# A change to a kernel

A Trainium2 kernel in raw Bass. Each change is traced through the code before it is run; then its result is given, and at the end why.

## The inputs

From the reference program:

~~~python
kernel_name = 'mk_prb_d4_jaxref_r8_53f7dc'
~~~

The reference program's inputs, by name, type and shape:

~~~text
L0_attn_x: float32 [2, 1024, 256]
L0_attn_W_in: float32 [1024, 256]
L0_attn_conv_w: float32 [512, 1, 4]
L0_attn_conv_b: float32 [512]
L0_attn_W_out: float32 [256, 512]
L0_attn_W_mlp1: float32 [1024, 256]
L0_attn_W_mlp2: float32 [256, 1024]
L0_ffn_base_w: float32 [256, 256]
L0_ffn_base_b: float32 [256]
L0_ffn_router_w: float32 [8, 256]
L0_ffn_router_b: float32 [8]
L0_ffn_lora_A: float32 [8, 256, 16]
L0_ffn_lora_B: float32 [8, 16, 256]
L1_attn_w_dq: float32 [192, 256]
L1_attn_w_uq: float32 [256, 192]
L1_attn_w_dkv: float32 [64, 256]
L1_attn_w_ukv: float32 [512, 64]
L1_attn_w_out: float32 [256, 256]
L1_ffn_lut: float32 [16]
L1_ffn_gate_idx: int32 [688, 256]
L1_ffn_up_idx: int32 [688, 256]
L1_ffn_down_idx: int32 [256, 688]
L2_attn_w_qkv: float32 [768, 256]
L2_attn_w_proj: float32 [256, 256]
L2_attn_b_proj: float32 [256]
L2_ffn_router_w: float32 [8, 256]
L2_ffn_w1: float32 [1024, 256]
L2_ffn_b1: float32 [1024]
L2_ffn_w2: float32 [256, 1024]
L2_ffn_b2: float32 [256]
L3_attn_q_w: float32 [256, 256]
L3_attn_k_w: float32 [256, 256]
L3_attn_v_w: float32 [256, 256]
L3_attn_g_w: float32 [256, 256]
L3_attn_out_w: float32 [256, 256]
L3_attn_fc1_w: float32 [256, 1024]
L3_attn_fc1_b: float32 [1024]
L3_attn_fc2_w: float32 [1024, 256]
L3_attn_fc2_b: float32 [256]
L3_attn_retn_norm_w: float32 [256]
L3_attn_final_norm_w: float32 [256]
L3_ffn_w_gate_up: float32 [2048, 256]
L3_ffn_w_proj: float32 [256, 1024]
~~~

## The kernel

This version passes the check below. Parts that the changes do not touch are left out, as marked.

~~~python
from contextlib import ExitStack
import concourse.bass as bass
from concourse import mybir
F32 = mybir.dt.float32
F32R = mybir.dt.float32r
BF16 = mybir.dt.bfloat16
U32 = mybir.dt.uint32
ALU = mybir.AluOpType
ACT = mybir.ActivationFunctionType
AX = mybir.AxisListType
P = 128
BATCH, SEQ, DIM = 2, 1024, 256
TOKENS = BATCH * SEQ
TILES = TOKENS // P
CHUNK = 512
CHUNKS = TOKENS // CHUNK
TPC = CHUNK // P
KD = DIM // P
# ... lines 19 to 21 left out
    def __init__(self, sem, per, by=1):
        self.sem, self.per, self.by = sem, per, by
    def at(self, turn, k=None):
        value = self.by * (self.per * turn + (self.per if k is None else k))
        return max(value, 0) if isinstance(value, int) else value
# ... lines 27 to 30 left out
        self.hi, self.lo = hi, lo
# ... lines 32 to 34 left out
    pe.matmul(out, stationary.hi, moving.hi, start=start, stop=False)
    pe.matmul(out, stationary.hi, moving.lo, start=False, stop=False)
    return pe.matmul(out, stationary.lo, moving.hi, start=False, stop=stop)
def build_layer0(nc, g, ins):
    DI, MLP, R, TAPS = 512, 1024, 16, 4
    NI, NM = DI // P, MLP // P
# ... lines 41 to 43 left out
    LAYER = "l0_"
    def sig(name, per, by=1):
        return Signal(sems(LAYER + name), per, by)
    sb = g.pool.alloc
# ... lines 48 to 58 left out
    xn = sb("xn", [P, TPC, DIM], F32)
    h = sb("h", [P, TPC, DIM], F32)
    x2 = sb("x2", [P, TPC, DIM], F32)
    xsum = sb("xsum", [P, TPC, DIM], F32)
    xnT = g.pool.split("xnT", [P, KD, CHUNK])
    hT = g.pool.split("hT", [P, KD, CHUNK])
# ... lines 65 to 86 left out
    weights = g.Weights(LAYER, [
# ... lines 88 to 91 left out
    consts_in = sig("consts_in", 4, 16)
    moments = sig("moments", 2 * TPC)
    scales = sig("scales", 6)
    normed = sig("normed", TPC)
    h_done = sig("h_done", TPC)
    tr_full = sig("tr_full", 7)
    tr_hi = sig("tr_hi", 7)
    tr_free = sig("tr_free", 7)
    fm_full = sig("fm_full", 2 * NI + NM)
    fm_act = sig("fm_act", 2 * NI + NM)
    fm_dve = sig("fm_dve", NM)
# ... lines 103 to 119 left out
    h2_done = sig("h2_done", TPC)
    xsum_done = sig("xsum_done", 2)
    TR = [bank[0], bank[1]]
# ... lines 123 to 129 stand in the diff
            for dst, name in ((conv_w, "L0_conv_w"), (conv_b, "L0_conv_b")):
                sp.dma_start(dst[:], ins[name]).then_inc(consts_in.sem, 16)
            for dst, name in ((base_b, "L0_ffn_base_b"), (router_b, "L0_ffn_router_b")):
                sp.dma_start(dst[:], ins[name].partition_broadcast(P)).then_inc(consts_in.sem, 16)
        def tensor(pe):
            def transpose_tiles(c, k, src, f, ready):
                pe.wait_ge(ready.sem, ready.at(c))
                pe.wait_ge(tr_free.sem, tr_free.at(c, k - 1))
                for t in range(TPC):
                    i = pe.transpose(TR[(7 * c + k) % 2][:, t * P:(t + 1) * P], src[:, t, f * P:(f + 1) * P], ident[:])
                i.then_inc(tr_full.sem, 1)
# ... lines 141 to 148 left out
            def wait_fm_free(eng, n):
# ... lines 150 to 152 left out
                else:
# ... lines 154 to 166 stand in the diff
                    pe.wait_ge(lg_done.sem, lg_done.at(c, p))
                    for q in range(2):
                        t = 2 * p + q
                        for f in range(KD):
                            m = product(pe, MID[:, q * 136:(q + 1) * 136], xnT[:, f, t * P:(t + 1) * P],
                                        w_ra[:, f, :], start=f == 0, stop=f == KD - 1)
                    m.then_inc(mid_full.sem, 1)
                weights.ready(pe, "out")
# ... lines 175 to 185 left out
                pe.wait_ge(tr_free.sem, tr_free.at(c, MID_T - 1))
                for t in range(TPC):
                    m = pe.transpose(TR[(7 * c + MID_T) % 2][:, t * P:(t + 1) * P], mid[:, t, :], ident[:])
                m.then_inc(tr_full.sem, 1)
                for f in range(KD):
                    transpose_tiles(c, H2_T + f, h, f, h2_done)
                pe.wait_ge(tr_free.sem, tr_free.at(c))
                weights.ready(pe, "lb")
                for j in range(NM):
                    feature_major(c, 2 * NI + j, w_m1, j, h2T, KD)
                for p in range(2):
# ... lines 197 to 199 left out
                    for q in range(2):
# ... lines 201 to 203 left out
                        for f in range(KD):
                            product(pe, out, xnT[:, f, tok], w_base[:, f, :], start=f == 0, stop=False)
                        product(pe, out, midT[:, tok], w_lb[:, :], start=False, stop=False)
                        for i in range(NM):
                            m = product(pe, out, hid[:, i, tok], w_m2[:, i, :], start=False, stop=i == NM - 1)
                    m.then_inc(tm_full.sem, 1)
        def scalar(act):
            def high(c, k, dst):
                act.wait_ge(tr_full.sem, tr_full.at(c, k + 1))
                act.activation(dst, TR[(7 * c + k) % 2][:], ACT.Copy).then_inc(tr_hi.sem, 1)
            for c in range(CHUNKS):
# ... lines 215 to 222 stand in the diff
                    act.wait_ge(y_done.sem, y_done.at(c - 1))
                act.wait_ge(halo_done.sem, halo_done.at(c))
                for j in range(2 * NI):
                    act.wait_ge(fm_full.sem, fm_full.at(c, j + 1))
# ... lines 227 to 232 stand in the diff
                    act.wait_ge(mid_full.sem, mid_full.at(c, p + 1))
# ... lines 234 to 243 left out
                high(c, MID_T, midT.hi[:, :])
                for f in range(KD):
                    high(c, H2_T + f, h2T.hi[:, f, :])
                for j in range(NM):
                    k = 2 * NI + j
# ... lines 249 to 261 stand in the diff
                    dve.bn_stats(stats[:, t, :], x[:, c * TPC + t, :]).then_inc(moments.sem, 1)
# ... lines 263 to 276 stand in the diff
                    dve.memset(xp[:, :, 0:HALO], 0.0).then_inc(halo_done.sem, 1)
                dve.wait_ge(halo_done.sem, halo_done.at(c))
                for tap in range(TAPS):
                    for j in range(NI):
                        src = xp[:, j, tap:tap + CHUNK]
# ... lines 282 to 333 left out
                for p in range(2):
                    dve.wait_ge(tm_full.sem, tm_full.at(c, p + 1))
                    dve.tensor_tensor(x2[:, 2 * p:2 * p + 2, :], TM[p][:].rearrange("p (q n) -> p q n", q=2),
                                      xn[:, 2 * p:2 * p + 2, :], ALU.add).then_inc(tm_free.sem, 1)
# ... lines 338 to 341 left out
                    dve.wait_ge(scales2.sem, scales2.at(c - 1))
# ... lines 343 to 353 stand in the diff
                        .then_inc(fm_dve.sem, 1)
                for p in range(2):
                    dve.wait_ge(tm_full.sem, tm_full.at(c, 3 + p))
                    dve.wait_ge(xsum_done.sem, xsum_done.at(c))
                    dve.tensor_tensor(x[:, c * TPC + 2 * p:c * TPC + 2 * p + 2, :],
# ... lines 359 to 366 stand in the diff
                n = [0]
# ... lines 368 to 377 left out
                if c:
                    pool.wait_ge(tr_full.sem, tr_full.at(c - 1))
                for t in range(TPC):
# ... lines 381 to 386 stand in the diff
                    pool.wait_ge(y_hi.sem, y_hi.at(c, j + 1))
# ... lines 388 to 408 left out
                pool.wait_ge(tr_full.sem, tr_full.at(c, H_T + 2))
                for t in range(TPC):
                    pool.tensor_scalar(h[:, t, :], x2[:, t, :], sc2[:, 0, t:t + 1], None, ALU.mult)\
                        .then_inc(h2_done.sem, 1)
# ... lines 413 to 415 left out
                pool.tensor_tensor(xsum[:], x[:, T0:T0 + TPC, :], x2[:], ALU.add).then_inc(xsum_done.sem, 1)
# ... lines 417 to 422 stand in the diff
        self.g = g
        self.xn = g.pool.alloc("xn", [P, TPC, DIM], F32)
# ... lines 425 to 429 left out
        self.normed = sig("normed", TPC)
    def moments_of(self, dve, c):
        if c:
            dve.wait_ge(self.scales.sem, self.scales.at(c - 1))
        for t in range(TPC):
            dve.bn_stats(self.stats[:, t, :], self.g.x[:, c * TPC + t, :]).then_inc(self.moments.sem, 1)
        for t in range(TPC):
            dve.wait_ge(self.moments.sem, self.moments.at(c, t + 1))
            dve.bn_aggr(self.mv[:, t, :], self.stats[:, t, :]).then_inc(self.moments.sem, 1)
    def scale(self, pool, c):
        pool.wait_ge(self.moments.sem, self.moments.at(c))
        if c:
            pool.wait_ge(self.normed.sem, self.normed.at(c - 1))
        pool.tensor_scalar(self.sc[:, 0, :], self.mv[:, :, 1], LN_EPS, None, ALU.add).then_inc(self.scales.sem, 1)
        pool.wait_ge(self.scales.sem, self.scales.at(c, 1))
        pool.tensor_tensor(self.sc[:, 1, :], self.sc[:, 0, :], self.g.minus_half[:, 0:TPC], ALU.pow)\
            .then_inc(self.scales.sem, 1)
    def normalise(self, dve, c):
        dve.wait_ge(self.scales.sem, self.scales.at(c))
        for t in range(TPC):
            dve.tensor_scalar(self.xn[:, t, :], self.g.x[:, c * TPC + t, :], self.mv[:, t, 0:1],
                              self.sc[:, 1, t:t + 1], ALU.subtract, ALU.mult).then_inc(self.normed.sem, 1)
def build_layer1(nc, g, ins):
    HEADS, HD, QC, KVC, INTER, LUT = 16, 16, 192, 64, 688, 16
    QH = QC // 2
    NF = -(-INTER // P)
# ... lines 456 to 460 left out
    SCALE = HD ** -0.5
    x, ident, bank = g.x, g.ident, g.bank
    sb, split = g.pool.alloc, g.pool.split
# ... lines 464 to 477 left out
    norm = Norm(g, sig)
    xn = norm.xn
    xnT = split("xnT", [P, KD, CHUNK])
# ... lines 481 to 508 left out
    weights = g.Weights("l1_", [
# ... lines 510 to 521 left out
    tr_full = sig("tr_full", KD)
    tr_hi = sig("tr_hi", KD)
    tr_free = sig("tr_free", KD)
# ... lines 525 to 572 left out
    def head_place(h):
# ... lines 574 to 585 stand in the diff
                if grp >= 2:
# ... lines 587 to 613 left out
        def tensor(pe):
# ... lines 615 to 624 left out
            def project(c):
                if c == 2:
                    pe.wait_ge(res_free.sem, res_free.at(0))
                pe.wait_ge(norm.normed.sem, norm.normed.at(c))
                for f in range(KD):
                    pe.wait_ge(tr_free.sem, tr_free.at(c, f))
                    for t in range(TPC):
                        m = pe.transpose(TR[f][:, t * P:(t + 1) * P], xn[:, t, f * P:(f + 1) * P], ident[:])
                    m.then_inc(tr_full.sem, 1)
                pe.wait_ge(tr_free.sem, tr_free.at(c))
# ... lines 635 to 777 left out
        def scalar(act):
            def high(c, u, n, dst, src):
                act.wait_ge(fm_full.sem, fm_full.at(c, u + 1))
                act.activation(dst, src, ACT.Copy).then_inc(fm_act.sem, 1)
            def project(c):
                for f in range(KD):
                    act.wait_ge(tr_full.sem, tr_full.at(c, f + 1))
                    if c:
                        act.wait_ge(tm_full.sem, tm_full.at(c - 1))
                    act.activation(xnT.hi[:, f, :], TR[f][:], ACT.Copy).then_inc(tr_hi.sem, 1)
# ... lines 788 to 814 left out
            def attend(b):
                G0 = GROUPS * b
                for G in range(G0, G0 + GROUPS):
                    for s in range(STEPS + 1):
                        if s < STEPS:
                            Q, j, first = steps()[s]
                            for head in range(GROUP):
# ... lines 822 to 824 left out
                                act.activation(pt[:, (s % 2) * GROUP + head, first:], ST[n % 3][:, first:], ACT.Exp,
                                               scale=SCALE).then_inc(st_free.sem, 1)
# ... lines 827 to 843 left out
        def vector(dve):
            dve.tensor_copy(ident16[:], ident[:]).then_inc(prep.sem, 1)
            dve.tensor_copy(masks[:], g.masks[:]).then_inc(prep.sem, 1)
# ... lines 847 to 852 stand in the diff
                if n:
# ... lines 854 to 856 left out
                for i in range(LUT):
                    dve.wait_ge(added.sem, added.at(n, i - 1))
                    dve.tensor_scalar(picked[:, i % 2, 0:width], index_f[:, 0:width], float(i), lut[:, i:i + 1],
# ... lines 860 to 873 stand in the diff
                    rows = QH if u < 2 else KVC if u == 2 else P
# ... lines 875 to 877 left out
                for j in range(NF):
                    width = P if j < NF - 1 else REST
                    u = NPROJ + 2 * j + 1
# ... lines 881 to 886 stand in the diff
                    dve.wait_ge(tm_full.sem, tm_full.at(c, 3 + p))
# ... lines 888 to 926 left out
            for b in range(BATCH):
                project(2 * b)
# ... lines 929 to 934 stand in the diff
                    pool.wait_ge(picked_done.sem, picked_done.at(n, i + 1))
# ... lines 936 to 940 left out
                    a.then_inc(added.sem, 1)
# ... lines 942 to 950 stand in the diff
# ... lines 951 to 953 left out
def build_layer2(nc, g, ins):
    HEADS, HD, MLP, TOP, CAPACITY = 8, 32, 1024, 2, 64
# ... lines 956 to 958 left out
    NM = MLP // P
    QT = SEQ // P
    x, ident, bank = g.x, g.ident, g.bank
    sb, split = g.pool.alloc, g.pool.split
# ... lines 963 to 969 left out
    w_2 = split("w_2", [P, NM, DIM])
    b_proj = sb("b_proj", [P, DIM], F32)
    b_1 = sb("b_1", [P, NM], F32)
    b_2 = sb("b_2", [P, DIM], F32)
    xnT = split("xnT", [P, KD, TOKENS])
    norm = Norm(g, sig)
    xn = norm.xn
    lg = sb("logits", [P, TILES, EXPERTS], F32)
    scale = sb("scale", [P, TILES], F32)
# ... lines 979 to 1004 left out
    weights = g.Weights("l2_", [
        ("q", w_q, ins["L2_w_q"]), ("kv", w_kv, ins["L2_w_kv"]), ("r", w_r, ins["L2_router"]),
        ("p", w_p, ins["L2_w_proj"]), ("1", w_1, ins["L2_w1"]), ("2", w_2, ins["L2_w2"])])
    consts_in = sig("consts_in", 5, 16)
    prep = sig("prep", 3)
    tr_full = sig("tr_full", KD)
    tr_hi = sig("tr_hi", KD)
    tr_free = sig("tr_free", KD)
# ... lines 1013 to 1046 left out
    class Programs:
        def sync(sp):
            sp.dma_start(block_mask[:], ins["L2_block_mask"]).then_inc(consts_in.sem, 16)
            sp.dma_start(b_1[:], ins["L2_b1"]).then_inc(consts_in.sem, 16)
            sp.dma_start(kept[:, 0, :, :].rearrange("p t e -> p (t e)"), ins["L2_tri"]).then_inc(consts_in.sem, 16)
            sp.dma_start(b_proj[:], ins["L2_b_proj"].partition_broadcast(P)).then_inc(consts_in.sem, 16)
            sp.dma_start(b_2[:], ins["L2_b2"].partition_broadcast(P)).then_inc(consts_in.sem, 16)
            weights.load(sp)
        def tensor(pe):
            def project(c):
                pe.wait_ge(norm.normed.sem, norm.normed.at(c))
# ... lines 1058 to 1326 left out
        def gpsimd(pool):
            weights.lows(pool)
            pool.wait_ge(consts_in.sem, consts_in.at(0))
            for c in range(CHUNKS):
                norm.scale(pool, c)
                pool.wait_ge(norm.normed.sem, norm.normed.at(c))
# ... lines 1333 to 1341 left out
def build_layer3(nc, g, ins):
    HEADS, HD, MLP, HID, GROUP = 16, 16, 1024, 1024, 64
# ... lines 1344 to 1346 left out
    NM, NH = MLP // P, HID // P
    QT = SEQ // P
    x, ident, bank = g.x, g.ident, g.bank
    sb, split = g.pool.alloc, g.pool.split
# ... lines 1351 to 1371 left out
    norm1, norm2, b_1 = const("norm1"), const("norm2"), const("b1")
    norm = Norm(g, sig)
    xn = norm.xn
    h = sb("h", [P, TPC, DIM], F32)
    x1 = xn
    hs = sb("rms_scale", [P, 5, TPC], F32)
# ... lines 1378 to 1380 left out
    xnT = split("xnT", [P, KD, CHUNK])
    hT = split("hT", [P, KD, CHUNK])
# ... lines 1383 to 1385 left out
    PIECE = 2 * DIM * 2
# ... lines 1387 to 1399 left out
    hid = split("hidden", [P, NM, CHUNK])
# ... lines 1401 to 1410 left out
    sgate = sb("sgate", [P, DIM], F32)
# ... lines 1412 to 1416 left out
    Sbd = sb("state_by_head", [P, KD, HPB * VW], F32)
# ... lines 1418 to 1424 stand in the diff
        ("2", w_2, ins["L3_w_fc2"])])
    GU_TILES, D_TILES = 2 * HID // P, KD
    pieces = [("gu", n) for n in range(GU_TILES * DIM // PIECE)] + [("d", n) for n in range(D_TILES * HID // PIECE)]
    consts_in = sig("consts_in", 2, 16)
# ... lines 1429 to 1433 left out
    t_out = sig("t_out", 2)
    prep = sig("prep", 3)
    TRU = 4 + 3 * TPC + 2
    tr_full = sig("tr_full", TRU)
    tr_act = sig("tr_act", TRU - TPC)
    tr_free = sig("tr_free", TRU)
    rms = sig("rms", 4)
    h_done = sig("h_done", TPC)
    h2_done = sig("h2_done", TPC)
# ... lines 1443 to 1447 left out
    vg_used = sig("vg_used", 2)
# ... lines 1449 to 1460 left out
    y_steps = sig("y_steps", 4)
    fm_full = sig("fm_full", 2 * NH + NM)
    fm_act = sig("fm_act", NH + NM)
    fm_dve = sig("fm_dve", NH)
    h_hi = sig("h_hi", NH + NM)
    h_lo = sig("h_lo", NH + NM)
# ... lines 1467 to 1471 left out
    xo_full = sig("xo_full", 1)
# ... lines 1473 to 1477 left out
# ... lines 1478 to 1484 stand in the diff
        return FM[(fm_full.per * c + u) % 2]
    def act_reads(k):
        if k < TILE_T:
            return k + 1
        if k >= H2_T:
            return TILE_T + 2 * TPC + k - H2_T + 1
        t, kind = divmod(k - TILE_T, 3)
        return TILE_T + 2 * t + (1 if kind == 0 else 2)
    def hid_pair(T, t):
        return range(2 * t, 2 * t + 2)
    class Programs:
        def sync(sp):
            sp.dma_start(consts[:], ins["L3_consts"]).then_inc(consts_in.sem, 16)
            sp.dma_start(b_2[:], ins["L3_fc2_b"].partition_broadcast(P)).then_inc(consts_in.sem, 16)
            for n, (kind, i) in enumerate(pieces):
# ... lines 1500 to 1503 left out
            sp.wait_ge(t_w16.sem, t_w16.at(len(pieces) - 1))
            weights.load(sp)
        def tensor(pe):
            pe.wait_ge(prep.sem, prep.at(0, 1))
            for n, (kind, i) in enumerate(pieces):
                pe.wait_ge(t_dve.sem, t_dve.at(n))
                for half in range(2):
                    pe.wait_ge(t_out.sem, t_out.at(n - 1, half + 1))
# ... lines 1512 to 1516 left out
            pe.wait_ge(t_out.sem, t_out.at(len(pieces) - 1))
            weights.ready(pe, "2")
            pe.wait_ge(prep.sem, prep.at(0))
            def transpose_tiles(c, k, src, f, ready):
                pe.wait_ge(ready.sem, ready.at(c))
                pe.wait_ge(tr_free.sem, tr_free.at(c, k - 1))
                for t in range(TPC):
                    i = pe.transpose(tr(c, k)[:, t * P:(t + 1) * P], src[:, t, f * P:(f + 1) * P], ident[:])
                i.then_inc(tr_full.sem, 1)
# ... lines 1526 to 1545 left out
            def retention(c, t):
# ... lines 1547 to 1564 left out
                pe.wait_ge(tr_free.sem, tr_free.at(c, k - 1))
                for b in range(4):
                    m = pe.transpose(tr(c, k)[:, b * P:(b + 1) * P], rk[:, b * P:(b + 1) * P], ident[:])
                m.then_inc(tr_full.sem, 1)
                pe.wait_ge(kd_done.sem, kd_done.at(T))
                pe.wait_ge(vg_used.sem, vg_used.at(T))
# ... lines 1571 to 1578 left out
                pe.wait_ge(tr_free.sem, tr_free.at(c, k + 1))
# ... lines 1580 to 1601 left out
                pe.wait_ge(tr_free.sem, tr_free.at(c, k))
                for b in range(4):
                    m = pe.transpose(tr(c, k + 1)[:, b * P:(b + 1) * P], oT[:, b * P:(b + 1) * P], ident[:])
                m.then_inc(tr_full.sem, 1)
            def retention_result(c, t):
                T = c * TPC + t
                k = TILE_T + 3 * t
                pe.wait_ge(y_steps.sem, y_steps.at(T))
                pe.wait_ge(tr_free.sem, tr_free.at(c, k + 1))
                for f in range(KD):
                    m = pe.transpose(tr(c, k + 2)[:, f * P:(f + 1) * P], y[:, f * P:(f + 1) * P], ident[:])
                m.then_inc(tr_full.sem, 1)
                pe.wait_ge(tr_free.sem, tr_free.at(c, k + 3))
                pe.wait_ge(at_used.sem, at_used.at(T))
                for f in range(KD):
                    m = product(pe, AT[0][:, 0:DIM], yT[:, f, :], w_o[:, f, :], start=f == 0, stop=f == KD - 1)
# ... lines 1618 to 1627 stand in the diff
                pe.wait_ge(x1_done.sem, x1_done.at(c * TPC + TPC - 1))
# ... lines 1629 to 1643 left out
                for f in range(KD):
                    transpose_tiles(c, H2_T + f, h, f, h2_done)
                pe.wait_ge(tr_free.sem, tr_free.at(c))
                for j in range(NM):
# ... lines 1648 to 1661 left out
        def scalar(act):
            for n, (kind, i) in enumerate(pieces):
# ... lines 1664 to 1667 left out
                for half in range(2):
                    act.wait_ge(t_full.sem, t_full.at(n, half + 1))
                    bank16 = FM[half].bitcast(BF16)[:, 0:4 * P]
                    if kind == "gu":
                        r = 4 * i + 2 * half
                        act.activation(w_gu[:, :, r * P:(r + 2) * P].rearrange("p f (r n) -> p r f n", r=2),
                                       bank16.rearrange("p (r f n) -> p r f n", r=2, f=KD), ACT.Copy).then_inc(t_out.sem, 1)
                    else:
                        act.activation(w_d[:, 4 * half:4 * half + 4, i * P:(i + 1) * P],
                                       bank16.rearrange("p (k n) -> p k n", k=4), ACT.Copy).then_inc(t_out.sem, 1)
# ... lines 1678 to 1685 left out
            def high(c, k, dst, width, scale=1.0):
                act.wait_ge(tr_full.sem, tr_full.at(c, k + 1))
                act.activation(dst, width, ACT.Copy, scale=scale).then_inc(tr_act.sem, 1)
            def result_high(c, t):
                k = TILE_T + 3 * t
                act.wait_ge(xo_full.sem, xo_full.at(c * TPC + t - 1))
                high(c, k + 2, yT.hi[:], tr(c, k + 2)[:, 0:DIM].rearrange("p (f n) -> p f n", f=KD))
            for c in range(CHUNKS):
# ... lines 1694 to 1702 stand in the diff
                    act.wait_ge(vg_full.sem, vg_full.at(T))
                    act.wait_ge(pv_done.sem, pv_done.at(T - 1))
                    act.activation(v[:, :, 0:HD], BB[:, 0:DIM].rearrange("p (h d) -> p h d", h=HEADS), ACT.Copy)\
                        .then_inc(vg_used.sem, 1)
                    hidden(c, 2 * t)
                    act.wait_ge(y_steps.sem, y_steps.at(T - 1))
                    act.activation(sgate[:], BB[:, DIM:], ACT.Silu).then_inc(vg_used.sem, 1)
                    if t:
                        result_high(c, t - 1)
                    high(c, k, kT[:], tr(c, k)[:, DIM:].rearrange("p (f n) -> p f n", f=KD))
# ... lines 1713 to 1715 left out
                    act.wait_ge(tr_free.sem, tr_free.at(c, k + 2))
                    act.wait_ge(xo_full.sem, xo_full.at(T - 1))
                    act.activation(osq[:], o[:], ACT.Square).then_inc(osq_done.sem, 1)
                result_high(c, TPC - 1)
                for f in range(KD):
                    high(c, H2_T + f, hT.hi[:, f, :], tr(c, H2_T + f)[:], norm2[:, f:f + 1])
                for j in range(NM):
# ... lines 1723 to 1725 left out
                    act.activation(hf[:, j % 2, :], fm(c, u)[:], ACT.Gelu_apprx_tanh, bias=b_1[:, j:j + 1])\
# ... lines 1727 to 1732 stand in the diff
                def raised(ins_):
# ... lines 1734 to 1760 left out
            dve.wait_ge(consts_in.sem, consts_in.at(0))
            weights.highs(dve)
            weights.ready(dve, "2")
            dve.wait_ge(t_out.sem, t_out.at(len(pieces) - 1))
            dve.memset(ones[:], 1.0).then_inc(prep.sem, 1)
            dve.memset(v[:, :, HD:VW], 1.0).then_inc(prep.sem, 1)
            def low(c, k, dst, src, scale=None):
                dve.wait_ge(tr_act.sem, tr_act.at(c, act_reads(k)))
                if scale is None:
                    i = dve.tensor_tensor(dst.lo, src, f32(dst.hi), ALU.subtract)
                else:
                    i = dve.scalar_tensor_tensor(out=dst.lo, in0=src, scalar=scale, in1=f32(dst.hi), op0=ALU.mult,
                                                 op1=ALU.subtract)
                i.then_inc(tr_free.sem, 1)
# ... lines 1775 to 1781 left out
            def retention(c, t):
# ... lines 1783 to 1789 left out
                if t:
                    dve.wait_ge(tr_full.sem, tr_full.at(c, k - 1))
                elif c:
                    dve.wait_ge(tr_full.sem, tr_full.at(c - 1, H2_T))
# ... lines 1794 to 1810 left out
                dve.tensor_tensor(qd[:], qT, q_decay[:], ALU.mult).then_inc(tr_free.sem, 1)
# ... lines 1812 to 1824 left out
                dve.wait_ge(tr_full.sem, tr_full.at(c, k + 2))
                heads = tr(c, k + 1)[:].rearrange("p (h w) -> p h w", w=VW)
# ... lines 1827 to 1837 left out
                dve.wait_ge(y_steps.sem, y_steps.at(T - 1))
                dve.tensor_tensor(o[:].rearrange("p (h d) -> p h d", h=HEADS), heads[:, :, 0:HD],
                                  sm[:, 3, :].unsqueeze(2).to_broadcast([P, HEADS, HD]), ALU.mult)\
                    .then_inc(tr_free.sem, 1)
                dve.wait_ge(osq_done.sem, osq_done.at(T))
                dve.tensor_reduce(sm[:, 4, :], osq[:].rearrange("p (h d) -> p h d", h=HEADS), AX.X, ALU.add)\
                    .then_inc(osum.sem, 1)
            def retention_result(c, t):
                T = c * TPC + t
                k = TILE_T + 3 * t
                low(c, k + 2, yT[:], tr(c, k + 2)[:, 0:DIM].rearrange("p (f n) -> p f n", f=KD))
# ... lines 1849 to 1863 stand in the diff
                for t in range(TPC):
                    dve.wait_ge(x1_done.sem, x1_done.at(c * TPC + t))
                    dve.bn_stats(st2[:, t, :], x1[:, t, :]).then_inc(x1_moments.sem, 1)
# ... lines 1867 to 1872 stand in the diff
                dve.wait_ge(inv_done.sem, inv_done.at(c))
                dve.wait_ge(xsum.sem, xsum.at(c))
                for p in range(2):
# ... lines 1876 to 1880 left out
                                                     scalar=inv[:, 1, t:t + 1], in1=rows, op0=ALU.mult, op1=ALU.add)
# ... lines 1882 to 1887 stand in the diff
                    dve.tensor_copy(hid.hi[:, j, :], hf[:, j % 2, :]).then_inc(h_hi.sem, 1)
                for p in range(2):
# ... lines 1890 to 1892 left out
                    dve.tensor_tensor(rows, (BA, BB)[p][:].rearrange("p (q n) -> p q n", q=2), rows, ALU.add)\
                        .then_inc(tm_free.sem, 1)
        def gpsimd(pool):
            pool.wait_ge(consts_in.sem, consts_in.at(0))
            weights.lows(pool)
            pool.wait_ge(t_out.sem, t_out.at(len(pieces) - 1))
            def hidden_low(c, k, j):
                pool.wait_ge(h_hi.sem, h_hi.at(c, k + 1))
                pool.tensor_tensor(hid.lo[:, j, :], hf[:, j % 2, :], f32(hid.hi[:, j, :]), ALU.subtract)\
                    .then_inc(h_lo.sem, 1)
# ... lines 1903 to 1913 left out
            def retention(c, t):
                T = c * TPC + t
                k = TILE_T + 3 * t
# ... lines 1917 to 1925 left out
                pool.wait_ge(tr_full.sem, tr_full.at(c, k - 2))
# ... lines 1927 to 1930 left out
                pool.tensor_tensor(kd[:].rearrange("p (h d) -> p h d", h=HEADS),
                                   rk[:, DIM:].rearrange("p (h d) -> p h d", h=HEADS),
                                   k_decay[:].unsqueeze(2).to_broadcast([P, HEADS, HD]), ALU.mult)\
# ... lines 1934 to 1951 stand in the diff
                pool.tensor_tensor(hs[:, 0, :], norm.mv[:, :, 1], rstd, ALU.mult).then_inc(rms.sem, 1)
# ... lines 1953 to 1959 left out
                if c:
                    pool.wait_ge(tr_full.sem, tr_full.at(c - 1))
# ... lines 1962 to 1967 stand in the diff
# ... lines 1968 to 1975 left out
                for t in range(TPC):
                    pool.tensor_scalar(h[:, t, :], x1[:, t, :], hs2[:, 3, t:t + 1], None, ALU.mult)\
                        .then_inc(h2_done.sem, 1)
# ... lines 1979 to 1981 left out
                pool.tensor_tensor(rows, rows, x1[:], ALU.add).then_inc(xsum.sem, 1)
# ... lines 1983 to 1988 stand in the diff
def l3_layout():
    qt = SEQ // P
    at, out = 0, []
    for name, n in (("cos", qt * 16), ("sin", qt * 16), ("row_scale", qt * 16), ("decay_mask", 16 * P),
                    ("q_decay", KD * P), ("k_decay", 16), ("tile_decay", KD), ("head_mask", 8), ("state_mask", 256),
                    ("norm1", KD), ("norm2", KD), ("b1", 8)):
# ... lines 1995 to 2035 left out
class Weights:
    def __init__(self, g, name, entries):
        self.stage = g.stage
        self.loaded = [g.sems(f"{name}stage_loaded{s}") for s in range(SLOTS)]
        self.high = g.sems(f"{name}weights_high")
        self.low = g.sems(f"{name}weights_low")
        self.pieces, self.last = [], {}
# ... lines 2043 to 2050 left out
    def load(self, sp):
        for n, (_, _, src, rows, width) in enumerate(self.pieces):
            if n >= SLOTS:
                sp.wait_ge(self.low, n - SLOTS + 1)
            sp.dma_start(self.stage[0:rows, n % SLOTS, 0:width], src).then_inc(self.loaded[n % SLOTS], 16)
    def highs(self, eng):
        for n, (hi, _, _, rows, width) in enumerate(self.pieces):
            eng.wait_ge(self.loaded[n % SLOTS], 16 * (n // SLOTS + 1))
            eng.tensor_copy(hi, self.stage[0:rows, n % SLOTS, 0:width]).then_inc(self.high, 1)
    def lows(self, eng):
        for n, (hi, lo, _, rows, width) in enumerate(self.pieces):
            eng.wait_ge(self.high, n + 1)
            eng.tensor_tensor(lo, self.stage[0:rows, n % SLOTS, 0:width], f32(hi), ALU.subtract)\
                .then_inc(self.low, 1)
    def ready(self, eng, key):
        eng.wait_ge(self.low, self.last[key])
# ... lines 2067 to 2079 left out
def build_program(nc, ins, out, stop_after=None):
    with ExitStack() as ctx:
# ... lines 2082 to 2092 left out
        g.x_in = Signal(g.sems("x_in"), CHUNKS, 16)
        g.consts_in = Signal(g.sems("consts_in"), 1, 16)
# ... lines 2095 to 2237 left out
    for name, (at, n) in L3_LAYOUT:
        consts[:, at:at + n] = table[name]
    d["L3_consts"] = consts
~~~

## The check

Each version is built for the chip and then run in the instruction-level simulator with its race detector on. The run must end, and the outputs must be finite and agree with the reference within bounds. A version can fail by a data race, a semaphore race, a deadlock, NaN or inf, wrong values, a read of memory that it has not written, or a refusal by the build. The simulator fills memory that was never written with NaN and refuses most reads of bytes that still belong to an earlier tile.

## Change 1, to the kernel above

~~~diff
--- before.py
+++ after.py
@@ -123,7 +123,7 @@
     FM = [bank[2], bank[3], bank[4]]
     MID = bank[5]
     TM = [bank[6], bank[7]]
-    XN_T, H_T, MID_T, H2_T = 0, 2, 4, 5
+    H_T, XN_T, MID_T, H2_T = 0, 2, 4, 5
     class Programs:
         def sync(sp):
             weights.load(sp)
@@ -154,13 +154,14 @@
                     eng.wait_ge(fm_dve.sem, fm_dve.at(c, k - 2 * NI + 1))
             for c in range(CHUNKS):
                 for f in range(KD):
-                    transpose_tiles(c, XN_T + f, xn, f, normed)
-                for f in range(KD):
                     transpose_tiles(c, H_T + f, h, f, h_done)
                 pe.wait_ge(tr_free.sem, tr_free.at(c, H_T + 2))
                 weights.ready(pe, "in")
                 for j in range(2 * NI):
                     feature_major(c, j, w_in, j, hT, KD)
+                    if j < KD:
+                        transpose_tiles(c, XN_T + j, xn, j, normed)
+                pe.wait_ge(tr_free.sem, tr_free.at(c, XN_T + 2))
                 weights.ready(pe, "ra")
                 for p in range(2):
                     pe.wait_ge(mid_act.sem, mid_act.at(c, p))
@@ -215,8 +216,6 @@
                 if c:
                     act.wait_ge(tm_full.sem, tm_full.at(c - 1))
                 for f in range(KD):
-                    high(c, XN_T + f, xnT.hi[:, f, :])
-                for f in range(KD):
                     high(c, H_T + f, hT.hi[:, f, :])
                 if c:
                     act.wait_ge(conv_done.sem, conv_done.at(c - 1))
@@ -227,6 +226,8 @@
                     n = fm_full.per * c + j
                     if j < NI:
                         act.activation(xp[:, j, HALO:], FM[n % 3][:], ACT.Copy).then_inc(fm_act.sem, 1)
+                        if j < KD:
+                            high(c, XN_T + j, xnT.hi[:, j, :])
                     else:
                         act.activation(zs[:, j - NI, :], FM[n % 3][:], ACT.Silu).then_inc(fm_act.sem, 1)
                 for p in range(2):
@@ -249,13 +250,11 @@
                     act.wait_ge(fm_full.sem, fm_full.at(c, k + 1))
                     act.activation(hid.hi[:, j, :], FM[(fm_full.per * c + k) % 3][:], ACT.Relu).then_inc(fm_act.sem, 1)
         def vector(dve):
-            weights.highs(dve)
-            dve.wait_ge(consts_in.sem, consts_in.at(0))
             dve.wait_ge(g.x_in.sem, g.x_in.at(0))
             def low(c, k, dst):
                 dve.wait_ge(tr_hi.sem, tr_hi.at(c, k + 1))
                 dve.tensor_tensor(dst.lo, TR[(7 * c + k) % 2][:], f32(dst.hi), ALU.subtract).then_inc(tr_free.sem, 1)
-            for c in range(CHUNKS):
+            def moments_of(c):
                 if c:
                     dve.wait_ge(scales.sem, scales.at(c - 1))
                 for t in range(TPC):
@@ -263,14 +262,22 @@
                 for t in range(TPC):
                     dve.wait_ge(moments.sem, moments.at(c, t + 1))
                     dve.bn_aggr(mv[:, t, :], stats[:, t, :]).then_inc(moments.sem, 1)
+            def normalise(c):
+                if c:
+                    dve.wait_ge(tr_full.sem, tr_full.at(c - 1))
                 dve.wait_ge(scales.sem, scales.at(c))
                 for t in range(TPC):
                     dve.tensor_scalar(xn[:, t, :], x[:, c * TPC + t, :], mv[:, t, 0:1], sc[:, 1, t:t + 1],
                                       ALU.subtract, ALU.mult).then_inc(normed.sem, 1)
+            moments_of(0)
+            normalise(0)
+            weights.highs(dve)
+            dve.wait_ge(consts_in.sem, consts_in.at(0))
+            for c in range(CHUNKS):
+                for f in range(KD):
+                    low(c, H_T + f, hT[:, f, :])
                 for f in range(KD):
                     low(c, XN_T + f, xnT[:, f, :])
-                for f in range(KD):
-                    low(c, H_T + f, hT[:, f, :])
                 if c * CHUNK % SEQ:
                     dve.tensor_copy(xp[:, :, 0:HALO], xp[:, :, CHUNK:CHUNK + HALO]).then_inc(halo_done.sem, 1)
                 else:
@@ -343,11 +350,15 @@
                 for t in range(TPC):
                     dve.wait_ge(moments2.sem, moments2.at(c, t + 1))
                     dve.bn_aggr(mv2[:, t, :], stats2[:, t, :]).then_inc(moments2.sem, 1)
+                if c + 1 < CHUNKS:
+                    moments_of(c + 1)
                 low(c, MID_T, midT[:])
                 for f in range(KD):
                     low(c, H2_T + f, h2T[:, f, :])
                 for j in range(NM):
                     k = 2 * NI + j
+                    if j == NM // 2 and c + 1 < CHUNKS:
+                        normalise(c + 1)
                     dve.wait_ge(fm_act.sem, fm_act.at(c, k + 1))
                     dve.scalar_tensor_tensor(out=hid.lo[:, j, :], in0=FM[(fm_full.per * c + k) % 3][:], scalar=0.0,
                                              in1=f32(hid.hi[:, j, :]), op0=ALU.max, op1=ALU.subtract)\
@@ -359,8 +370,7 @@
                                       TM[p][:].rearrange("p (q n) -> p q n", q=2),
                                       xsum[:, 2 * p:2 * p + 2, :], ALU.add).then_inc(tm_free.sem, 1)
         def gpsimd(pool):
-            weights.lows(pool)
-            for c in range(CHUNKS):
+            def scale(c):
                 pool.wait_ge(moments.sem, moments.at(c))
                 if c:
                     pool.wait_ge(normed.sem, normed.at(c - 1))
@@ -381,6 +391,9 @@
                     pool.wait_ge(normed.sem, normed.at(c, t + 1))
                     pool.tensor_scalar(h[:, t, :], xn[:, t, :], sc[:, 5, t:t + 1], None, ALU.mult)\
                         .then_inc(h_done.sem, 1)
+            scale(0)
+            weights.lows(pool)
+            for c in range(CHUNKS):
                 pool.wait_ge(gate_dve.sem, gate_dve.at(c, 2 * TPC + 1))
                 pool.tensor_tensor(gs[:, 1, :], g.euler[:, 0:TPC], gs[:, 0, :], ALU.pow).then_inc(gate_pow.sem, 1)
                 for j in range(NI):
@@ -417,6 +430,8 @@
                 pool.wait_ge(xsum_done.sem, xsum_done.at(c, 1))
                 pool.tensor_tensor(xsum[:], xsum[:], base_b[:].unsqueeze(1).to_broadcast([P, TPC, DIM]), ALU.add)\
                     .then_inc(xsum_done.sem, 1)
+                if c + 1 < CHUNKS:
+                    scale(c + 1)
     return Programs
 class Norm:
     def __init__(self, g, sig):
@@ -574,12 +589,12 @@
         return h // 8, HD * (h % 8)
     class Programs:
         def sync(sp):
+            weights.load(sp)
             sp.dma_start(lut[:], ins["L1_lut"].partition_broadcast(P)).then_inc(lut_in.sem, 16)
             for n, (_, src, width) in enumerate(ghosts):
                 if n:
                     sp.wait_ge(idx_f.sem, idx_f.at(n - 1))
                 sp.dma_start(index[:, 0:width], src).then_inc(idx_in.sem, 16)
-            weights.load(sp)
             sp.wait_ge(prep.sem, prep.at(0))
             def stack(G):
                 b, grp = divmod(G, GROUPS)
@@ -847,6 +862,9 @@
             dve.memset(v[:, :, :, HD:VW], 1.0).then_inc(prep.sem, 1)
             dve.wait_ge(prep.sem, prep.at(0, 3))
             dve.tensor_copy(one_row[:], v[0:1, 0, 0, HD:HD + 1].to_broadcast([1, SEQ])).then_inc(prep.sem, 1)
+            norm.moments_of(dve, 0)
+            norm.normalise(dve, 0)
+            weights.highs(dve)
             dve.wait_ge(lut_in.sem, lut_in.at(0))
             for n, (dst, _, width) in enumerate(ghosts):
                 dve.wait_ge(idx_in.sem, idx_in.at(n))
@@ -860,14 +878,13 @@
                                       ALU.is_equal, ALU.mult).then_inc(picked_done.sem, 1)
                 dve.wait_ge(added.sem, added.at(n))
                 dve.tensor_copy(dst.hi[:].rearrange("p a b -> p (a b)"), table[:, 0:width]).then_inc(ghost_hi.sem, 1)
-            weights.highs(dve)
             def project(c):
-                norm.moments_of(dve, c)
-                norm.normalise(dve, c)
                 for f in range(KD):
                     dve.wait_ge(tr_hi.sem, tr_hi.at(c, f + 1))
                     dve.tensor_tensor(xnT.lo[:, f, :], TR[f][:], f32(xnT.hi[:, f, :]), ALU.subtract)\
                         .then_inc(tr_free.sem, 1)
+                if c + 1 < CHUNKS:
+                    norm.moments_of(dve, c + 1)
                 tokens = slice((c % 2) * CHUNK, (c % 2 + 1) * CHUNK)
                 for u, dst in enumerate((q1[:, 0, :], q1[:, 1, :], kv1[:], q[:, 0, tokens], q[:, 1, tokens],
                                          k[:, 0, tokens], k[:, 1, tokens])):
@@ -881,6 +898,9 @@
                     dve.wait_ge(fm_full.sem, fm_full.at(c, u + 1))
                     dve.wait_ge(fm_act.sem, fm_act.at(c, NPROJ + j + 1))
                     dve.wait_ge(h_lo.sem, h_lo.at(c, j - 1))
+                    if j == NF // 2 and c + 1 < CHUNKS:
+                        dve.wait_ge(tr_full.sem, tr_full.at(c))
+                        norm.normalise(dve, c + 1)
                     dve.tensor_tensor(hf[0:width, j % 2, :], FM[(fm_full.per * c + u) % 3][0:width, :],
                                       sg[0:width, j % 2, :], ALU.mult).then_inc(fm_dve.sem, 1)
                 for p in range(2):
@@ -929,6 +949,8 @@
                 project(2 * b + 1)
                 attend(b)
         def gpsimd(pool):
+            norm.scale(pool, 0)
+            weights.lows(pool)
             for n, (dst, _, width) in enumerate(ghosts):
                 flat = [part[:].rearrange("p a b -> p (a b)") for part in (dst.hi, dst.lo)]
                 for i in range(LUT):
@@ -942,9 +964,9 @@
                 pool.wait_ge(ghost_hi.sem, ghost_hi.at(n))
                 pool.tensor_tensor(flat[1], table[:, 0:width], f32(flat[0]), ALU.subtract).then_inc(ghost_lo.sem, 1)
                 pool.wait_ge(ghost_lo.sem, ghost_lo.at(n))
-            weights.lows(pool)
             for c in range(CHUNKS):
-                norm.scale(pool, c)
+                if c + 1 < CHUNKS:
+                    norm.scale(pool, c + 1)
                 for j in range(NF):
                     width = P if j < NF - 1 else REST
                     pool.wait_ge(h_hi.sem, h_hi.at(c, j + 1))
@@ -1418,7 +1440,7 @@
     oT = rot[:, 0, :, :].rearrange("p h d -> p (h d)")
     o = sb("o", [P, DIM], F32)
     osq = sb("o_squares", [P, DIM], F32)
-    y = osq
+    y = sb("y", [P, DIM], F32)
     sm = sb("small", [P, 8, HEADS], F32)
     weights = g.Weights("l3_", [
         ("qkvg", w_qkvg, ins["L3_w_qkvg"]), ("o", w_o, ins["L3_w_out"]), ("1", w_1, ins["L3_w_fc1"]),
@@ -1478,7 +1500,7 @@
     xsum = sig("xsum", 2)
     TR, FM, AT = [bank[0], bank[1]], [bank[2], bank[3]], [bank[6], bank[7]]
     BA, BB = bank[4], bank[5]
-    XN_T, H_T, TILE_T, H2_T = 0, 2, 4, 4 + 3 * TPC
+    H_T, XN_T, TILE_T, H2_T = 0, 2, 4, 4 + 3 * TPC
     def tr(c, k):
         return TR[(TRU * c + k) % 2]
     def fm(c, u):
@@ -1618,10 +1640,10 @@
                 m.then_inc(xo_full.sem, 1)
             for c in range(CHUNKS):
                 for f in range(KD):
+                    transpose_tiles(c, H_T + f, h, f, h_done)
+                for f in range(KD):
                     transpose_tiles(c, XN_T + f, xn, f, norm.normed)
-                for f in range(KD):
-                    transpose_tiles(c, H_T + f, h, f, h_done)
-                pe.wait_ge(tr_free.sem, tr_free.at(c, H_T + 2))
+                pe.wait_ge(tr_free.sem, tr_free.at(c, XN_T + 2))
                 for t in range(TPC):
                     retention(c, t)
                 retention_result(c, TPC - 1)
@@ -1694,9 +1716,9 @@
                 if c:
                     act.wait_ge(tm_full.sem, tm_full.at(c - 1))
                 for f in range(KD):
+                    high(c, H_T + f, hT.hi[:, f, :], tr(c, H_T + f)[:], norm1[:, f:f + 1])
+                for f in range(KD):
                     high(c, XN_T + f, xnT.hi[:, f, :], tr(c, XN_T + f)[:])
-                for f in range(KD):
-                    high(c, H_T + f, hT.hi[:, f, :], tr(c, H_T + f)[:], norm1[:, f:f + 1])
                 for t in range(TPC):
                     T = c * TPC + t
                     k = TILE_T + 3 * t
@@ -1727,6 +1749,8 @@
                         .then_inc(fm_act.sem, 1)
         def vector(dve):
             dve.tensor_copy(ident16[:], ident[:]).then_inc(prep.sem, 1)
+            norm.moments_of(dve, 0)
+            norm.normalise(dve, 0)
             HALF_UP = 0.501953125
             for n, (kind, i) in enumerate(pieces):
                 step = [0]
@@ -1849,15 +1873,10 @@
                 dve.wait_ge(xo_full.sem, xo_full.at(T))
                 dve.tensor_tensor(x1[:, t, :], AT[0][:, 0:DIM], xn[:, t, :], ALU.add).then_inc(x1_done.sem, 1)
             for c in range(CHUNKS):
-                if c:
-                    dve.wait_ge(xsum.sem, xsum.at(c - 1, 1))
-                    dve.wait_ge(h2_done.sem, h2_done.at(c - 1))
-                norm.moments_of(dve, c)
-                norm.normalise(dve, c)
+                for f in range(KD):
+                    low(c, H_T + f, hT[:, f, :], tr(c, H_T + f)[:], norm1[:, f:f + 1])
                 for f in range(KD):
                     low(c, XN_T + f, xnT[:, f, :], tr(c, XN_T + f)[:])
-                for f in range(KD):
-                    low(c, H_T + f, hT[:, f, :], tr(c, H_T + f)[:], norm1[:, f:f + 1])
                 for t in range(TPC):
                     retention(c, t)
                 retention_result(c, TPC - 1)
@@ -1867,6 +1886,8 @@
                 for t in range(TPC):
                     dve.wait_ge(x1_moments.sem, x1_moments.at(c, t + 1))
                     dve.bn_aggr(mv2[:, t, :], st2[:, t, :]).then_inc(x1_moments.sem, 1)
+                if c + 1 < CHUNKS:
+                    norm.moments_of(dve, c + 1)
                 dve.wait_ge(ms_full.sem, ms_full.at(c))
                 dve.tensor_scalar(inv[:, 0, :], AT[0][:, 0:TPC], 1.0 / HID, FFN_EPS, ALU.mult, ALU.add)\
                     .then_inc(ms_used.sem, 1)
@@ -1882,6 +1903,10 @@
                     i.then_inc(tm_free.sem, 1)
                 for f in range(KD):
                     low(c, H2_T + f, hT[:, f, :], tr(c, H2_T + f)[:], norm2[:, f:f + 1])
+                if c + 1 < CHUNKS:
+                    dve.wait_ge(xsum.sem, xsum.at(c, 1))
+                    dve.wait_ge(h2_done.sem, h2_done.at(c))
+                    norm.normalise(dve, c + 1)
                 for j in range(NM):
                     dve.wait_ge(fm_act.sem, fm_act.at(c, NH + j + 1))
                     dve.wait_ge(tm_full.sem, tm_full.at(c, 2))
@@ -1934,18 +1959,20 @@
                     .then_inc(kd_done.sem, 1)
                 swiglu(c, 2 * t)
                 swiglu(c, 2 * t + 1)
+                pool.wait_ge(tr_free.sem, tr_free.at(c, k + 2))
+                pool.wait_ge(vg_used.sem, vg_used.at(T))
+                pool.wait_ge(xo_full.sem, xo_full.at(T - 1))
+                pool.tensor_tensor(y[:], o[:], sgate[:], ALU.mult).then_inc(y_steps.sem, 1)
                 pool.wait_ge(osum.sem, osum.at(T))
                 pool.tensor_scalar(sm[:, 5, :], sm[:, 4, :], 1.0 / HD, RMS_EPS, ALU.mult, ALU.add).then_inc(y_steps.sem, 1)
-                pool.wait_ge(y_steps.sem, y_steps.at(T, 1))
+                pool.wait_ge(y_steps.sem, y_steps.at(T, 2))
                 pool.tensor_tensor(sm[:, 5, :], sm[:, 5, :], g.minus_half16[:], ALU.pow).then_inc(y_steps.sem, 1)
-                pool.wait_ge(vg_used.sem, vg_used.at(T))
-                pool.tensor_tensor(y[:], o[:], sgate[:], ALU.mult).then_inc(y_steps.sem, 1)
                 pool.wait_ge(y_steps.sem, y_steps.at(T, 3))
                 pool.tensor_tensor(y[:].rearrange("p (h d) -> p h d", h=HEADS),
                                    y[:].rearrange("p (h d) -> p h d", h=HEADS),
                                    sm[:, 5, :].unsqueeze(2).to_broadcast([P, HEADS, HD]), ALU.mult)\
                     .then_inc(y_steps.sem, 1)
-            for c in range(CHUNKS):
+            def rms_scale(c):
                 norm.scale(pool, c)
                 rstd = norm.sc[:, 1, :]
                 pool.wait_ge(norm.scales.sem, norm.scales.at(c))
@@ -1962,6 +1989,8 @@
                 for t in range(TPC):
                     pool.wait_ge(norm.normed.sem, norm.normed.at(c, t + 1))
                     pool.tensor_scalar(h[:, t, :], xn[:, t, :], hs[:, 3, t:t + 1], None, ALU.mult).then_inc(h_done.sem, 1)
+            rms_scale(0)
+            for c in range(CHUNKS):
                 for t in range(TPC):
                     retention(c, t)
                 pool.wait_ge(x1_moments.sem, x1_moments.at(c))
@@ -1983,6 +2012,8 @@
                 pool.wait_ge(xsum.sem, xsum.at(c, 1))
                 pool.tensor_tensor(rows, rows, b_2[:].unsqueeze(1).to_broadcast([P, TPC, DIM]), ALU.add)\
                     .then_inc(xsum.sem, 1)
+                if c + 1 < CHUNKS:
+                    rms_scale(c + 1)
                 for j in range(NM):
                     hidden_low(c, NH + j, j)
     return Programs
~~~

### Trace

1. The hunks in order.
   - L0 constants: `H_T, XN_T` become 0 and 2, which swaps the `TR` turn numbers.
   - L0 tensor: h transposes come first; xn transposes move into the `feature_major` loop for `j < KD`; a wait on `tr_free.at(c, XN_T + 2)` is added.
   - L0 scalar: the two `high(c, XN_T + f, ...)` calls move into the `2 * NI` loop, after the `xp` activation.
   - L0 vector: `moments_of` and `normalise` become functions, called early for c = 0 and for c + 1 inside chunk c. `weights.highs` moves after them. `low` handles H_T, then XN_T, both before the halo write.
   - L0 gpsimd: `scale(c)` is a function, with `scale(0)` before `weights.lows` and `scale(c + 1)` at the chunk's end.
   - L1: the weight load moves ahead of the lut DMA; norm and weight work move before the ghosts; norm runs one chunk ahead.
   - L3: `y` gets its own buffer of 256 fp32; H_T and XN_T swap; the norm is hoisted; the gate multiply moves before the pow; `rms_scale` is hoisted.

2. L0 turn numbers. `tr_full`, `tr_hi` and `tr_free` have `per` 7. For c = 0 the turns are h: k = 0, 1; xn: k = 2, 3; mid: 4; h2: 5, 6. Does each engine issue them in that order? PE: h 0 and 1, then xn 2 after `feature_major(c, 0)` and xn 3 after `feature_major(c, 1)`. Scalar: H 0 and 1, then XN in the `j` loop. DVE: `low` H 0 and 1, then XN 2 and 3. The counts agree, and `TR[(7 * c + k) % 2]` alternates banks 0, 1, 0, 1. The order is consistent; where the calls stand among other waits remains to be checked.

3. L0 start-up. DVE runs `moments_of(0)`: four bn_stats and four bn_aggr give `moments` = 8 = `moments.at(0)`. Pool in `scale(0)` waits for 8, produces the six `scales`, then waits for each `normed`. DVE in `normalise(0)` waits `scales.at(0)` = 6, and writes xn, giving `normed` = 4. Pool writes h, giving `h_done` = 4, then enters `weights.lows`. DVE enters `weights.highs`. Does Pool wait for a DVE weight increment before the scales? No: `scale(0)` stands before `weights.lows`. The start-up moves.

4. L0 chunk 0, PE. `transpose_tiles(0, 0, h, ...)` waits `h_done` 4 and `tr_free.at(0, -1)` = 6 - 7 + ... by the formula 7 * 0 + (-1), clamped to 0. It gives `tr_full` = 1. The second waits `tr_free` ≥ 0 and gives 2. Then PE waits `tr_free.at(0, 2)` = 2.

5. Scalar, chunk 0. `high(0, 0)` waits `tr_full` 1, giving `tr_hi` 1; `high(0, 1)` gives `tr_hi` 2. DVE `low(0, 0)` and `low(0, 1)` wait `tr_hi` 1 and 2, giving `tr_free` 2. PE proceeds past `weights.ready(pe, "in")` to `feature_major(0, 0, ...)`, which fills an `FM` bank and should bring `fm_full` to 1. PE then runs `transpose_tiles(0, 2, xn, ...)` with `normed` 4 and `tr_free.at(0, 1)` = 1, so `tr_full` reaches 3.

6. Where does the scalar engine stand now? After the H highs, its next unconditional line in the chunk is `act.wait_ge(halo_done.sem, halo_done.at(c))`, at the loop body's indentation; the `y_done` wait above it belongs to `if c`. Only afterwards comes `for j in range(2 * NI)`, with the `fm_full` wait, the `xp` activation and, inside `if j < KD`, `high(c, XN_T + j, xnT.hi[:, j, :])`. So the third `tr_hi` increment lies behind `halo_done.at(0)`.

7. Who raises `halo_done`? The printed increments are on DVE: `dve.tensor_copy(xp[:, :, 0:HALO], ...).then_inc(halo_done.sem, 1)` or, for c = 0, `dve.memset(xp[:, :, 0:HALO], 0.0).then_inc(halo_done.sem, 1)`. `halo_done.at(0)` equals `per`; the line that sets `per` is left out, but a semaphore used this way needs at least 1. DVE itself waits `halo_done.at(c)` right after the one increment, so one per chunk fits.

8. Does DVE reach the memset? Before it stands `low(c, XN_T + f, xnT[:, f, :])`. For c = 0, f = 0 it waits `tr_hi.at(0, 3)` = 3. `tr_hi` is 2 and only `high` raises it in the printed code. In the old order all four highs came before the scalar's halo wait, so DVE's four lows could finish first. In the new order scalar waits for the halo, which DVE writes after the XN lows, and DVE's first XN low waits for a `tr_hi` that scalar raises after the halo wait. Could the scalar engine skip ahead? The Trainium skill states that the ScalarE and VectorE queues are strict FIFO, so neither later instruction passes its blocked one. The cycle is closed:
   - scalar: `halo_done` ≥ per, now 0;
   - DVE: `tr_hi` ≥ 3, now 2.
   PE stops soon after: turn 3 needs `tr_free.at(0, 2)` = 2, which is already met, but scalar never drains `FM` or `TR`, so the later `tr_free.at(0, XN_T + 2)` = 4 never comes.

9. Is anything met earlier that would fail first? In step 3 each xn, h and stats access has a wait. The weight staging is ordered by `loaded`, `high` and `low` as before. PE's xn transpose into `TR[0]` follows `tr_free` 1, DVE's release of that bank. No unordered access appears before the stall.

10. The L1 and L3 hunks briefly. L1's `norm.normalise(dve, c + 1)` waits `tr_full.at(c)`, the release of `xn`. In L3 the new `y` adds 1 KiB per partition; the SBUF total cannot be formed from the printed lines. In L3 the gate multiply waits `tr_free.at(c, k + 2)`, the count after which `o` is written by DVE, and `xo_full.at(T - 1)` protects `y`; the pow waits step 2 and the last multiply step 3, so those counts match the new order. `result_high` for t - 1 needs `y_steps` of the preceding tile only. Scalar's sgate write waits `y_steps.at(T - 1)`, which covers the earlier reader. Nothing here comes before layer 0's stall.

11. Weighing: the cycle between scalar and DVE in layer 0, chunk 0 has no dependence on timing, and it precedes every later layer's work. The remaining unknown is the SBUF space for 1 KiB, a small risk of refusal. The expected failure is a deadlock, in the first chunk of layer 0.

Verdict before the run: it deadlocks (chance of passing: 3 in 100).

### Result

The version deadlocked.

~~~text
DeadlockException: Deadlock detected!
simulate(): machine quiescent with 48 timeline(s) still parked — deadlock:
  core 0 I-12521: parked on SemWait { wait: SyncWait { sync_type: semaphore, id: 116, ant_name: Some("l0_tr_hi"), wait_mode: sem_ge_imm, wait_value: Some(3), wait_reg: None }, receive_overhead_ns: 7 }
  core 0 I-16225: parked on SemWait { wait: SyncWait { sync_type: semaphore, id: 130, ant_name: Some("l0_gate_dve"), wait_mode: sem_ge_imm, wait_value: Some(9), wait_reg: None }, receive_overhead_ns: 35 }
  core 0 I-435: parked on SemWait { wait: SyncWait { sync_type: semaphore, id: 119, ant_name: Some("l0_fm_act"), wait_mode: sem_ge_imm, wait_value: Some(1), wait_reg: None }, receive_overhead_ns: 29 }
[cut]
~~~

## Trying a fix

Step 8 found it: `l0_tr_hi` 3 is DVE's XN low; `l0_gate_dve` 9 is Pool downstream. The halo write must precede the XN lows. Layer 3 repeats the slip: `norm.normalise(dve, 0)` awaits `scales`, behind Pool's `weights.lows` and `t_out`, which need later DVE work; it must follow these.

~~~diff
--- before.py
+++ after.py
@@ -277,10 +277,10 @@
                 for f in range(KD):
                     low(c, H_T + f, hT[:, f, :])
-                for f in range(KD):
-                    low(c, XN_T + f, xnT[:, f, :])
                 if c * CHUNK % SEQ:
                     dve.tensor_copy(xp[:, :, 0:HALO], xp[:, :, CHUNK:CHUNK + HALO]).then_inc(halo_done.sem, 1)
                 else:
                     dve.memset(xp[:, :, 0:HALO], 0.0).then_inc(halo_done.sem, 1)
+                for f in range(KD):
+                    low(c, XN_T + f, xnT[:, f, :])
                 dve.wait_ge(halo_done.sem, halo_done.at(c))
                 for tap in range(TAPS):
@@ -1751,5 +1751,4 @@
             dve.tensor_copy(ident16[:], ident[:]).then_inc(prep.sem, 1)
             norm.moments_of(dve, 0)
-            norm.normalise(dve, 0)
             HALF_UP = 0.501953125
             for n, (kind, i) in enumerate(pieces):
@@ -1789,4 +1788,5 @@
             dve.memset(ones[:], 1.0).then_inc(prep.sem, 1)
             dve.memset(v[:, :, HD:VW], 1.0).then_inc(prep.sem, 1)
+            norm.normalise(dve, 0)
             def low(c, k, dst, src, scale=None):
                 dve.wait_ge(tr_act.sem, tr_act.at(c, act_reads(k)))
~~~

Scalar's halo wait is now met by a DVE write that needs only the two H highs; the XN highs then release the XN lows. In layer 3 Pool can finish `weights.lows` and reach `rms_scale(0)` before DVE waits for its scales. No semaphore count changes. The remaining risks are buffers shared in left-out lines, such as layer 1's `xn` and ghost storage, and the space for `y`. A pass is more likely than not. Chance of passing: 72 in 100.

The patched version passed the check.

The pass confirms that the two reorderings clear the deadlocks together; no run tested either alone, and the patched version was not run on a chip. It cures the fault with no added wait, but gives up layer 3's early `normalise(0)`. The try's "it must follow these" is false: Pool's `weights.lows` and `t_out` wait could instead move behind `rms_scale(0)`, if no wait or shared buffer in left-out lines forbids it. The try's "The halo write must precede the XN lows" is too strict as well: scalar's two XN highs placed ahead of its halo wait would also open that cycle, since PE can issue both XN transposes before it needs an `FM` bank back from scalar.

## Why change 1 failed

The rule is in-order issue, from the Trainium skill's FIFO queues, applied to the code's waits: an increment behind a blocked wait does not come until that wait is met, and never comes if a chain of waits, through one engine or several, leads from what that wait needs back to that increment. Before the change scalar issued all four highs ahead of its halo wait, so DVE's four lows could finish and the memset followed.

The same rule gives the second cycle, in layer 3, where no message showed it. Before the change DVE's `norm.normalise(dve, 0)` stood behind `weights.highs(dve)`, which Pool's `weights.lows(pool)` needs.

By this rule a chip would hang too; not run.

The trace in hindsight. Steps 6 to 8 decided it, and found the cause that the message shows. Step 4's "6 - 7 + ..." is false: `tr_free.at(0, -1)` is max(7 * 0 - 1, 0) = 0.

Step 11's "The remaining unknown is the SBUF space" is false: step 10 passed over layer 3's cycle between DVE's `normalise` and Pool's `weights.lows`, which the patched version lacks. That the program was built and run settles the space doubt.

Step 8 names a later PE wait, `tr_free` 4; the message shows `l0_fm_act` ≥ 1, which likely stops PE sooner. Step 7 rested on the left-out `per` of `halo_done`, and step 3 on left-out lines for the six scales.

To carry over. When a change moves waits or increments on one in-order engine, list the waits now ahead of each increment and check that no chain of waits, through one engine or several, leads from the increments they need back to that increment; do this for every layer's start-up, and not only up to the first cycle found.
